# A change to a kernel

A Trainium2 kernel in raw Bass. Each change is traced through the code before it is run; then its result is given, and at the end why.

## The inputs

From the reference program:

~~~python
kernel_name = 'mk_adj_ffn_d2_adj_r2_2003b8'
~~~

The reference program's inputs, by name, type and shape:

~~~text
x: float32 [4096, 128]
adj: float32 [4096, 4096]
L0_gnn_gat_W: float32 [3, 128, 128]
L0_gnn_gat_a: float32 [3, 256, 1]
L0_gnn_edge_Wih: float32 [384, 128]
L0_gnn_edge_Whh: float32 [384, 128]
L0_gnn_edge_bih: float32 [384]
L0_gnn_edge_bhh: float32 [384]
L0_gnn_node_Wih: float32 [384, 128]
L0_gnn_node_Whh: float32 [384, 128]
L0_gnn_node_bih: float32 [384]
L0_gnn_node_bhh: float32 [384]
L0_ffn_Wr: float32 [128, 8]
L0_ffn_W1s: float32 [128, 512]
L0_ffn_b1s: float32 [512]
L0_ffn_W2s: float32 [512, 128]
L0_ffn_b2s: float32 [128]
L0_ffn_W1p: float32 [8, 128, 512]
L0_ffn_b1p: float32 [8, 512]
L0_ffn_W2p: float32 [8, 512, 128]
L0_ffn_b2p: float32 [8, 128]
L1_gnn_W1: float32 [128, 16]
L1_gnn_W2: float32 [16, 128, 128]
L1_gnn_b: float32 [16, 128]
L1_ffn_Wg: float32 [128, 8]
L1_ffn_bg: float32 [8]
L1_ffn_bias: float32 [8]
L1_ffn_W1: float32 [8, 128, 256]
L1_ffn_b1: float32 [8, 256]
L1_ffn_W2: float32 [8, 256, 128]
L1_ffn_b2: float32 [8, 128]
~~~

## The kernel

This version passes the check below. Parts that the changes do not touch are left out, as marked.

~~~python
import math
from contextlib import ExitStack
import concourse.bass as bass
from concourse import mybir
F32, BF16, FP16 = mybir.dt.float32, mybir.dt.bfloat16, mybir.dt.float16
I32, I16, F8 = mybir.dt.int32, mybir.dt.int16, mybir.dt.float8e4
BYTES = {F32: 4, BF16: 2, FP16: 2, I32: 4, I16: 2, F8: 1}
ALU = mybir.AluOpType
ACT = mybir.ActivationFunctionType
AX = mybir.AxisListType.X
ROP = bass.bass_isa.ReduceOp
ds = bass.ds
P = 128
N = 4096
NT = N // P
CH = 512
NC = N // CH
# ... lines 18 to 21 left out
CW = 1024
NW = N // CW
TS = 4
AS = 4
# ... lines 26 to 28 left out
QT = 8
LEVEL = 64
KL = 21
STEP = 55.5
SHIFT = 713.0 / 64.0
PART = KL * HEADS
# ... lines 35 to 41 left out
EPS = 1e-5
SLOPE = 0.2
K1 = 16
NE = 8
FFN0 = (9, 4)
FFN1 = (8, 2)
C_ID, C_OFF, C_ONE, C_SD, C_SC, C_KK, C_PR, C_SG, C_AV, C_ST, C_END = (
# ... lines 49 to 51 left out
def build(nc, a, out):
    with ExitStack() as ctx:
        base = (nc.sbuf_base + 63) // 64 * 64
        KB = 1024
        small = [base]
        R = base + 6 * KB
        def sb(name, shape, dt, kb=None):
            size = BYTES[dt] * math.prod(shape[1:])
            if kb is None:
                off = small[0]
                small[0] = (off + size + 63) // 64 * 64
                assert small[0] <= R
            else:
                off = R + int(kb * KB)
            return nc.alloc_sbuf_tensor_at(name, shape, dt, offset=off)
# ... lines 67 to 78 left out
        ident, offd = cst[:, C_ID:C_ID + P], cst[:, C_OFF:C_OFF + P]
# ... lines 80 to 83 left out
        mean = cst[:, C_AV:C_AV + P]
# ... lines 85 to 91 left out
        stat = sb("stat", [P, 6, NT], F32)
        zero = sb("zero", [P, CH], BF16)
        xT = sb("xT", [P, N], F32, 0)
# ... lines 95 to 102 stand in the diff
        uvr = sb("uvr", [P, NT, 6], F32, 59)
        keep = sb("keep", [P, NT * N], F8, 0)
        Ar = [sb(f"Ar{i}", [P, N], F32, 128 + 16 * i) for i in range(MS)]
# ... lines 106 to 141 left out
        KR = sb("KR", [P, HEADS, N], I16, 100)
        RD = sb("RD", [P, HEADS, RB], F32, 124)
        esP = sb("esP", [P, HEADS, N], F32, 136)
        esT = esP[:, 0, :]
# ... lines 146 to 151 stand in the diff
        gZ = [sb(f"gZ{i}", [P, CH], F32, 44 + 2 * i) for i in range(2)]
        gM = [sb(f"gM{i}", [P, CH], F32, 48 + 2 * i) for i in range(2)]
        gU = [sb(f"gU{i}", [P, CH], F32, 52 + 2 * i) for i in range(2)]
        Wr = sb("Wr", [P, NE], F32, 62.25)
# ... lines 156 to 162 left out
        fWs = [sb(f"fWs{i}", [P, 18 * KB // 4], F32, 64 + 18 * i) for i in range(2)]
        fB1 = sb("fB1", [P, 36], F32, 100)
        fB2 = sb("fB2", [P, 9], F32, 100.5)
        hTp = [sb(f"hTp{i}", [P, N], BF16, 101 + 8 * i) for i in range(2)]
# ... lines 167 to 169 left out
        fW = [[sb(f"fW{i}{j}", [P, 18 * KB // 4], BF16, 162 + 18 * i + 9 * j) for j in range(2)]
              for i in range(2)]
        hidp = [sb(f"hidp{i}", [P, 2, CW], BF16, 64 + 4 * i) for i in range(9)]
        bw2f = sb("bw2f", [P, K1 * P], F32, 64)
        bw2 = [sb(f"bw2{i}", [P, K1 * P], BF16, 72 + 4 * i) for i in range(2)]
        bw1 = sb("bw1", [P, K1], F32, 80)
        bw1b = [sb(f"bw1b{i}", [P, K1], BF16, 80.25 + .25 * i) for i in range(2)]
# ... lines 177 to 179 left out
        h3b = [sb(f"h3b{i}", [P, N], BF16, 84 + 8 * i) for i in range(2)]
        prod = [sb(f"prod{i}", [P, P, K1], F32, 100 + 8 * i) for i in range(2)]
        nodek = sb("nodek", [P, NT, K1], F32, 116)
# ... lines 183 to 188 left out
        psum = ctx.enter_context(nc.psum_tensor("psum", [P, NC, CH], F32))
        flat = psum[:, :, :].rearrange("p b c -> p (b c)")
# ... lines 191 to 197 left out
        def S(*names):
            return [sem(n) for n in names]
        cst_in, x_in, gat_in, spilled = S("cst_in", "x_in", "gat_in", "spilled")
# ... lines 201 to 207 stand in the diff
        neg_rows, neg_tot, nsign_ok, x_sum, x_in2, x_mask, x_diag = S(
            "neg_rows", "neg_tot", "nsign_ok", "x_sum", "x_in2", "x_mask", "x_diag")
        range_l, range_g, groups_ok, frac_ok, wm_ok = S(
# ... lines 211 to 224 left out
        gbr_ok, g_in, g_ps, g_gate, g_nin, g_tanh, g_new, g_scaled, g_used, dve_upd, seen = S(
            "gbr_ok", "g_in", "g_ps", "g_gate", "g_nin", "g_tanh", "g_new", "g_scaled", "g_used", "dve_upd", "seen")
        r_in, r_ps, r_sel, r_exp, r_tr, r_mk8, r_out = S(
            "r_in", "r_ps", "r_sel", "r_exp", "r_tr", "r_mk8", "r_out")
        up_done, act_done, down_done, y_used = [S(f"{n}_0", f"{n}_1") for n in
# ... lines 230 to 236 stand in the diff
            "b_x_hi", "b_x")
        l_in = S("l_in0", "l_in1", "l_in2", "l_in3")
        l_hi, l_lo, l_mm, l_add = S("l_hi", "l_lo", "l_mm", "l_add")
# ... lines 240 to 245 stand in the diff
        block = ctx.enter_context(nc.Block())
        @block.sync
        def _(sp):
            sp.dma_start(cst[:, :], a["consts"]).then_inc(cst_in, 16)
            sp.dma_start(xT[:, :], a["xT"]).then_inc(x_in, 16)
# ... lines 251 to 254 left out
            for n in range(MS, NT):
                if n == NT // 2:
                    sp.wait_ge(ln_done, 2)
                    sp.dma_start(hT_d, hT[:, :]).then_inc(spilled, 16)
# ... lines 259 to 283 left out
            sp.dma_start(hT[:, :], hT_d).then_inc(th_in, 16)
# ... lines 285 to 298 left out
            for s in range(TS):
                sp.wait_ge(t_out[s], nsign * (16 * NT // TS) + 16)
# ... lines 301 to 306 stand in the diff
            with sp.Fori(0, NRB) as rb:
                with sp.Fori(0, nsign) as sg:
# ... lines 309 to 326 left out
            def ffn_loads(k, nE, nF):
                if k == 1:
                    sp.wait_ge(l_mm, NT + 4)
                for name, tile in (("Wr", Wr[:, :]), ("rb", rb2[:, :, :]),
                                   ("W1", fWs[0][:, 0:nE * nF * P]), ("W2", fWs[1][:, 0:nE * nF * P]),
                                   ("B1", fB1[:, 0:nE * nF]), ("B2", fB2[:, 0:nE])):
# ... lines 333 to 340 left out
                def weights(q, e):
                    sp.dma_start(mB[e][:, :], mk_d[k][e, ds(q * CW, CW)].partition_broadcast(P)).then_inc(mB_in[e // 2], 16)
# ... lines 343 to 373 left out
        def _(pool):
# ... lines 375 to 396 left out
            for rb in range(NRB):
                with pool.Fori(0, nsign) as sg:
                    for lo, hi in ((0, rb * TPB), (rb * TPB, rb * TPB + TPB), (rb * TPB + TPB, NT)):
                        if lo == hi:
                            continue
                        with pool.Fori(lo // AS, hi // AS) as i:
                            for s in range(AS):
# ... lines 404 to 408 left out
                                else:
                                    pool.sem_inc(a_prep, 1)
                                pool.wait_ge(a_hi, n + 1)
                if rb > 0:
                    head_sums(rb - 1)
# ... lines 414 to 434 stand in the diff
                pool.wait_ge(b_prod_d, n + 3)
                pool.wait_ge(b_sum, n + 1)
                pool.tensor_tensor(halves[s][:, :, :], prod[s][:, :, 0:K1 // 2], prod[s][:, :, K1 // 2:],
                                   ALU.add).then_inc(b_half, 1)
            def split_x(n, s):
                hi = Xb[0][:, ds(n, 1), :].rearrange("p o f -> p (o f)")
                pool.wait_ge(b_x_hi, n + 1)
                pool.tensor_tensor(Xb[1][:, ds(n, 1), :].rearrange("p o f -> p (o f)"), xf[s][:, :], hi,
                                   ALU.subtract).then_inc(b_x, 1)
            pool.sem_inc(b_half, 2)
            pool.sem_inc(b_x, 2)
# ... lines 446 to 453 left out
        def ln_scalar(act):
# ... lines 455 to 463 left out
            def deviation(hf):
                act.wait_ge(ln_var, hf + 1)
                nc.scalar.activation(stat[:, 3, 16 * hf:16 * hf + 16], stat[:, 2, 16 * hf:16 * hf + 16],
                                     ACT.Sqrt).then_inc(ln_std, 1)
            def turned_back(hf):
                act.wait_ge(ln_back, hf + 1)
                nc.scalar.activation(hT[:, hf * N // 2:(hf + 1) * N // 2], flat[:, hf * N // 2:(hf + 1) * N // 2],
                                     ACT.Copy).then_inc(ln_done, 1)
# ... lines 472 to 479 left out
            negative(3)
            negative(4)
# ... lines 482 to 497 stand in the diff
            act.wait_ge(nsign_ok, 1)
            nsign = act.value_load(nsg[0:1, 0:1], min_val=1, max_val=2)
# ... lines 500 to 561 left out
            def gates(n, s):
                act.wait_ge(g_ps, n + 1)
                act.wait_ge(g_new, n + 1)
# ... lines 565 to 568 left out
            def candidate(n, s):
                act.wait_ge(g_nin, n + 3)
# ... lines 571 to 575 left out
                    candidate(2 * q + s, s)
# ... lines 577 to 592 stand in the diff
                    act.wait_ge(act_done[k], q * (nE * nF) + 2 + j + 1)
                    act.wait_ge(down_done[k], q * nE + (j - ring) // nF + hold + 1)
                    nc.scalar.activation(hidp[j % ring][:, 0, :], hid[j % HB][:, :],
                                         ACT.Copy).then_inc(hid_hi[k], 1)
                def hidden(q, j):
                    act.wait_ge(hid_lo[k], q * (nE * nF) + j + 1)
                    act.wait_ge(up_done[k], q * (nE * nF) + j + 1)
                    nc.scalar.activation(hid[j % HB][:, :], flat[:, j % 2 * CW:j % 2 * CW + CW], func,
                                         bias=fB1[:, j:j + 1]).then_inc(act_done[k], 1)
                    if j % 2:
                        high(q, j - 1)
                        if k == 1:
                            high(q, j)
                for j in range(HB):
                    hidden(0, j)
                act.wait_ge(r_sel, 3 * k + 2)
                nc.scalar.activation(rs[:, 3, :], rs[:, 2, :], ACT.Exp).then_inc(r_exp, 1)
                for b in range(4):
                    act.wait_ge(r_tr, 4 * k + b + 1)
                    half = N // 2 + b % 2 * (N // 4)
                    nc.scalar.activation(mk8[:, b * N // 4:(b + 1) * N // 4], flat[0:NE, half:half + N // 4],
                                         ACT.Copy).then_inc(r_mk8, 1)
                with act.Fori(0, NW - 1) as q:
                    for j in range(HB, nE * nF):
                        hidden(q, j)
                    for j in range(HB):
# ... lines 619 to 635 stand in the diff
                act.wait_ge(b_ps, n + 1)
                act.wait_ge(b_half, n + 1)
                for k in range(K1 // 2):
# ... lines 639 to 642 left out
            def high_x(n, s):
                act.wait_ge(b_sum, n + 3)
                nc.scalar.activation(Xb[0][:, ds(n, 1), :].rearrange("p o f -> p (o f)"), xf[s][:, :],
                                     ACT.Copy).then_inc(b_x_hi, 1)
# ... lines 647 to 655 left out
            with act.Fori(0, NT // 4) as i:
                for s in range(4):
# ... lines 658 to 664 stand in the diff
                for t in range(16 * hf, 16 * hf + 16):
                    last = nc.tensor.transpose(flat[:, t * P:(t + 1) * P], xT[:, t * P:(t + 1) * P], ident)
                last.then_inc(ln_turned, 1)
            for hf in range(2):
                pe.wait_ge(ln_normed, hf + 1)
# ... lines 670 to 697 stand in the diff
            pe.wait_ge(x_in, 16)
            ln_tensor(pe)
            pe.wait_ge(gat_in, 32)
            pe.wait_ge(ln_done, 2)
# ... lines 702 to 712 left out
            for b in range(2):
                nc.tensor.matmul(psum[:, b, 0:288], zero[:, 0:P], zero[:, 0:288], start=True, stop=False,
                                 skip_group_check=True)
# ... lines 716 to 737 left out
            def levels(mask, w, done):
                for q in range(NC):
                    last = nc.tensor.matmul(psum[:, q, :], w,
                                            mask(q * CH, CH), start=False, stop=False,
                                            skip_group_check=True)
                last.then_inc(done, 1)
            with pe.Fori(0, groups) as g:
                pe.wait_ge(lv_ind, 24 * g + 1)
                for q in range(NC):
                    nc.tensor.matmul(psum[:, q, :], zero[:, 0:P], zero[:, :], start=True, stop=False,
                                     skip_group_check=True)
                for t in range(NT):
                    if t % QT == 0:
                        pe.wait_ge(lv_w, 4 * g + t // QT + 1)
                        nc.tensor.matmul(psum[:, 0, 0:1], zero[:, 0:P], zero[:, 0:1], start=False, stop=False,
                                         skip_group_check=True)
# ... lines 754 to 758 left out
                nc.tensor.matmul(psum[:, 0, 0:1], zero[:, 0:P], zero[:, 0:1], start=False, stop=False,
                                 skip_group_check=True).then_inc(lv_all, 1)
# ... lines 761 to 781 left out
            def attend(rb, m, s):
# ... lines 783 to 787 left out
                for h in (HEADS, 0, 1, 2):
# ... lines 789 to 796 left out
                    hi = Ahi[s % AS][:, :] if h == HEADS else ph[s % 2][:, h, :]
                    lo = Alo[s % AS][:, :] if h == HEADS else pl[s % 2][:, h, :]
# ... lines 799 to 804 left out
            for rb in range(NRB):
                for s in range(AU):
                    attend(rb, 0, s)
# ... lines 808 to 814 stand in the diff
                for s in range(2):
                    src = (nsT, esT)[s][:, nlast(q)]
                    hh = hT[:, nlast(q)]
                    pe.wait_ge(g_nin, 2 * q + s + 1)
# ... lines 819 to 824 left out
                                         start=False, stop=True)
# ... lines 826 to 842 stand in the diff
                        j = e * nF + f
                        pe.wait_ge(act_done[k], q * (nE * nF) + j + 1)
                        for w, (x, y) in enumerate(parts):
# ... lines 846 to 850 left out
                def down(q, e):
                    pe.wait_ge(y_used[k], q * nE + e + (2 if nE % 2 and e == 0 else 1))
                    for f in range(nF):
                        j = e * nF + f
                        pe.wait_ge(hid_lo[k], q * (nE * nF) + HB + j + 1)
                        for w, (x, y) in enumerate(parts):
                            for b in range(2):
                                last = nc.tensor.matmul(psum[:, 4 + e % 2 * 2 + b, :],
                                                        fW[1][x][:, j * P:(j + 1) * P],
                                                        hidp[j % ring][:, y, b * CH:b * CH + CH],
                                                        start=(f == 0 and w == 0), stop=(f == nF - 1 and w == 2))
                    last.then_inc(down_done[k], 1)
                pe.wait_ge(r_sel, 3 * k + 1)
# ... lines 864 to 869 stand in the diff
                    last = nc.tensor.transpose(flat[0:NE, N // 2 + t % 16 * P:N // 2 + t % 16 * P + P],
                                               s1[:, t, :], ident)
# ... lines 872 to 874 left out
                with pe.Fori(0, NW - 1) as q:
                    for e in range(nE):
                        up(q + (e + lag) // nE, (e + lag) % nE)
                        down(q, e)
                for e in range(nE):
# ... lines 880 to 900 stand in the diff
                    n = 2 * i + s
# ... lines 902 to 911 left out
            pe.wait_ge(b_in, 64)
            nc.tensor.matmul(psum[:, 0, 0:P], bw1T[:, :], bb[:, :], start=True, stop=True).then_inc(b_node, 1)
            pe.wait_ge(b_node_ok, 2)
            for q in range(NC):
                nc.tensor.matmul(psum[:, q, :], wb[:, :], hT[:, q * CH:(q + 1) * CH], start=True, stop=False,
                                 skip_group_check=True)
            pe.wait_ge(b_x, NT + 2)
            pe.sem_inc(l_mm, 4)
            with pe.Fori(0, NT // 4) as i:
                for s in range(4):
# ... lines 922 to 924 left out
                    for w, mv in ((0, A4hi), (0, A4lo), (1, A4hi)):
                        for q in range(NC):
                            last = nc.tensor.matmul(psum[:, q, :], Xb[w][:, ds(n, 1), :].rearrange("p o f -> p (o f)"),
# ... lines 928 to 934 stand in the diff
            V = nc.vector
            c = Chain(dve, dve_steps)
            def inverse_root(t):
                c.link(V.reciprocal(stat[:, 4, t], stat[:, 3, t]))
                c.link(V.tensor_tensor(stat[:, 5, t], stat[:, 4, t], stat[:, 4, t], ALU.mult))
                c.link(V.tensor_tensor(stat[:, 5, t], stat[:, 5, t], stat[:, 2, t], ALU.mult))
                c.link(V.tensor_scalar(stat[:, 5, t], stat[:, 5, t], -0.5, 1.5, ALU.mult, ALU.add))
                return V.tensor_tensor(stat[:, 4, t], stat[:, 4, t], stat[:, 5, t], ALU.mult)
# ... lines 943 to 950 left out
            def ln_vector():
                def centred(hf):
                    t = slice(16 * hf, 16 * hf + 16)
                    ps = flat[:, hf * N // 2:(hf + 1) * N // 2].rearrange("p (t f) -> p t f", f=P)
                    dve.wait_ge(ln_turned, hf + 1)
                    c.link(V.tensor_reduce(stat[:, 0, t], ps, AX, ALU.add))
                    c.link(V.tensor_scalar(stat[:, 1, t], stat[:, 0, t], 1.0 / P, None, ALU.mult))
                    V.tensor_tensor(hn[:, t, :], ps, stat[:, 1, t].unsqueeze(2).to_broadcast([P, 16, P]),
                                    ALU.subtract).then_inc(ln_centred, 1)
                def variance(hf):
                    t = slice(16 * hf, 16 * hf + 16)
                    dve.wait_ge(ln_squared, hf + 1)
                    c.link(V.tensor_reduce(stat[:, 0, t], sq[:, :, :], AX, ALU.add))
                    V.tensor_scalar(stat[:, 2, t], stat[:, 0, t], 1.0 / P, EPS, ALU.mult, ALU.add).then_inc(ln_var, 1)
                def normed(hf):
                    t = slice(16 * hf, 16 * hf + 16)
                    dve.wait_ge(ln_std, hf + 1)
                    dve.wait_ge(ln_var, hf + 1)
                    dve.wait_ge(ln_centred, hf + 1)
                    c.link(inverse_root(t))
                    V.tensor_tensor(hn[:, t, :], hn[:, t, :], stat[:, 4, t].unsqueeze(2).to_broadcast([P, 16, P]),
                                    ALU.mult).then_inc(ln_normed, 1)
# ... lines 973 to 979 left out
                variance(1)
# ... lines 981 to 1005 stand in the diff
            ln_vector()
# ... lines 1007 to 1013 left out
            ps = psum[:, 1, 0:6 * NT].rearrange("p (t x) -> p t x", x=6)
# ... lines 1015 to 1090 left out
            def level_weights(l, sg, g, cap, exp, last):
                rows = QT * HEADS
# ... lines 1093 to 1100 left out
                def weighted(k):
                    th = slice(sg * NT * HEADS + k * rows, sg * NT * HEADS + (k + 1) * rows)
                    high = lw[:, QT * k:QT * k + QT, 0:PART]
# ... lines 1104 to 1119 left out
            with dve.Fori(0, groups) as g:
# ... lines 1121 to 1149 left out
                def gathered(q):
                    c_q = slice(q * CH, (q + 1) * CH)
# ... lines 1152 to 1163 left out
            with dve.Fori(0, nsign) as sg:
                def scaled(t, s):
                    dve.wait_ge(t_ps, sg * NT + t + 1)
                    dve.wait_ge(t_lo, sg * NT + t + 1)
                    V.scalar_tensor_tensor(
                        out=tf[s][:, :, :], in0=psum[:, s, :].rearrange("p (h f) -> p h f", f=P),
                        scalar=sgn[:, ds(sg, 1)],
                        in1=wm4[:, ds(sg * NT + t, 1), :].rearrange("p o h -> p (o h)").unsqueeze(2)
                        .to_broadcast([P, HEADS + 1, P]),
                        op0=ALU.mult, op1=ALU.mult).then_inc(t_mul, 1)
                def low(t, s):
                    dve.wait_ge(t_hi, sg * NT + t + 1)
                    V.tensor_tensor(tb[s][:, :, 1, :], tf[s][:, :, :], tb[s][:, :, 0, :],
                                    ALU.subtract).then_inc(t_lo, 1)
# ... lines 1178 to 1194 left out
            def weighted_parts(rb, m, s):
# ... lines 1196 to 1204 left out
                V.tensor_tensor(pl[s % 2][:, :, :], ss[s % 2][:, :, :],
                                Alo[s % AS][:, :].unsqueeze(1).to_broadcast([P, HEADS, RB]), ALU.mult).then_inc(a_pl, 1)
# ... lines 1207 to 1215 left out
            for rb in range(NRB):
# ... lines 1217 to 1219 left out
                        evacuate(rb - 1)
                with dve.Fori(1, nsign * (NT // AU)) as m:
# ... lines 1222 to 1228 stand in the diff
            dve.sem_inc(g_nin, 2)
            dve.sem_inc(g_new, 2)
            def reset(q, s, n):
                gc = Chain(dve, dve_gru, n)
                dve.wait_ge(g_new, n + 1)
# ... lines 1234 to 1237 left out
                V.tensor_tensor(gM[s][:, :], gM[s][:, :], psum[:, 4 * s + 2, :], ALU.add).then_inc(g_nin, 1)
            def update(q, s, n):
                gc = Chain(dve, dve_upd, 2 * n)
                dve.wait_ge(g_tanh, n + 1)
                dve.wait_ge(g_used, n + 1)
                gc.link(V.tensor_tensor(gU[s][:, :], hT[:, nlast(q)], gM[s][:, :], ALU.subtract))
                gc.link(V.tensor_tensor(gU[s][:, :], gU[s][:, :], gZ[s][:, :], ALU.mult))
                V.tensor_tensor(gU[s][:, :], gU[s][:, :], gM[s][:, :], ALU.add).then_inc(g_new, 1)
# ... lines 1246 to 1253 left out
            def ffn_vector(k, nE, nF):
                fsem, per = (dve_ffn0, dve_ffn1)[k], 2 * NE + (nE - NE)
                credits, hold, ring, lag = 2, (3, 4)[k], (9, 8)[k], (1, 2)[k]
# ... lines 1257 to 1268 stand in the diff
                for r, sel in enumerate((s1, s2)):
                    c.link(V.tensor_reduce(rs[:, r, :], lg[:, :, :], AX, ALU.max))
                    c.link(V.tensor_tensor(rq[:, :, :], lg[:, :, :], rs[:, r, :].unsqueeze(2).to_broadcast(T),
# ... lines 1272 to 1279 left out
                V.tensor_tensor(rs[:, 2, :], rs[:, 1, :], rs[:, 0, :], ALU.subtract).then_inc(r_sel, 1)
                dve.wait_ge(r_exp, k + 1)
                c.link(V.tensor_scalar(rs[:, 5, :], rs[:, 3, :], 1.0, None, ALU.add))
                c.link(V.reciprocal(rs[:, 6, :], rs[:, 5, :]))
                c.link(V.tensor_tensor(rs[:, 7, :], rs[:, 6, :], rs[:, 3, :], ALU.mult))
# ... lines 1285 to 1290 stand in the diff
                        dve.wait_ge(down_done[k], q * nE + (j - ring) // nF + hold + 1)
                        V.tensor_copy(hidp[j % ring][:, 0, :], hid[j % HB][:, :]).then_inc(hid_hd, 1)
                    def lo(j):
                        if k == 1:
                            dve.wait_ge(hid_hi[k], q * (nE * nF) + j + 1)
                        elif j % 2:
                            dve.wait_ge(hid_hd, q * (nE * nF // 2) + j // 2 + 1)
                        else:
                            dve.wait_ge(hid_hi[k], q * (nE * nF // 2) + j // 2 + 1)
                        V.tensor_tensor(hidp[j % ring][:, 1, :], hid[j % HB][:, :], hidp[j % ring][:, 0, :],
                                        ALU.subtract).then_inc(hid_lo[k], 1)
                    for j in range(e * nF, (e + 1) * nF, 2):
                        if k == 0:
                            hi(j + 1)
                        lo(j)
                        lo(j + 1)
                def weighted(q, e, f):
                    xq, p = xT[:, wide(q)], e - (nE - NE)
# ... lines 1309 to 1319 left out
                    dve.sem_inc(y_used[k], 1)
# ... lines 1321 to 1327 left out
                for e in range(lag):
                    high(0, e)
# ... lines 1330 to 1344 stand in the diff
            def products(n, s):
                dve.wait_ge(b_ps, n + 1)
                dve.wait_ge(b_half, n + 1)
                V.tensor_tensor(prod[s][:, :, K1 // 2:].rearrange("p f k -> p k f"),
                                psum[:, 4 * s + 2:4 * s + 4, :].rearrange("p b (k f) -> p (b k) f", f=P),
                                nodek[:, ds(n, 1), K1 // 2:].rearrange("p o k -> p (o k)").unsqueeze(2)
                                .to_broadcast([P, K1 // 2, P]), ALU.mult).then_inc(b_prod_d, 1)
# ... lines 1352 to 1363 left out
            dve.wait_ge(b_node, 2)
            V.tensor_copy(wb[:, :], psum[:, 0, 0:P]).then_inc(b_node_ok, 1)
            with dve.Fori(0, NT // 4) as i:
                for s in range(4):
                    dve.wait_ge(l_hi, 4 * i + s + 1)
                    dve.wait_ge(l_mm, 4 * i + s + 1)
                    V.tensor_tensor(A4lo[s][:, :], A4[s][:, :], A4hi[s][:, :], ALU.subtract).then_inc(l_lo, 1)
            dve.wait_ge(l_mm, NT + 4)
            for q in range(NC):
                xq = xT[:, q * CH:(q + 1) * CH]
# ... lines 1374 to 1380 stand in the diff
    import concourse.bacc as bacc
    from concourse import mybir as mb
    from concourse.bass_utils import run_bass_kernel_spmd as run
    g = {k: np.asarray(v) for k, v in inputs.items()}
# ... lines 1385 to 1395 left out
    for h in range(HEADS):
        for part in range(2):
            rows = slice(part * PART + h * KL, part * PART + (h + 1) * KL)
# ... lines 1399 to 1403 left out
    consts[:, C_KK:C_KK + KL] = np.arange(KL)
    consts[:, C_PR:C_PR + NE] = NE - np.arange(NE)
    consts[:, C_SG], consts[:, C_SG + 1] = 1, -1
# ... lines 1407 to 1412 stand in the diff
        "gatWT": g[p0 + "gat_W"].transpose(2, 0, 1).reshape(P, -1),
        "gatA": g[p0 + "gat_a"].reshape(HEADS, 2, P).transpose(2, 0, 1),
        "gruW": np.stack([g[p0 + n].T for n in ("edge_Wih", "edge_Whh", "node_Wih", "node_Whh")], 1),
        "gruB": np.stack([tiles_last(g[p0 + n], 3) for n in ("edge_bih", "edge_bhh", "node_bih", "node_bhh")], 1),
# ... lines 1417 to 1443 left out
~~~

## The check

Each version is built for the chip and then run in the instruction-level simulator with its race detector on. The run must end, and the outputs must be finite and agree with the reference within bounds. A version can fail by a data race, a semaphore race, a deadlock, NaN or inf, wrong values, a read of memory that it has not written, or a refusal by the build. The simulator fills memory that was never written with NaN and refuses most reads of bytes that still belong to an earlier tile.

## Change 1, to the kernel above

~~~diff
--- before.py
+++ after.py
@@ -95,8 +95,7 @@
         hT = sb("hT", [P, N], F32, 16)
         hn = sb("hn", [P, NT, P], F32, 32)
         sq = sb("sq", [P, NT // 2, P], F32, 48)
-        hc = sb("hc", [P, N], F32, 32)
-        sqT = [sb(f"sqT{i}", [P, CH], F32, kb) for i, kb in enumerate((48, 50, 120, 122))]
+        sqT = [sb(f"sqT{i}", [P, CH], F32, kb) for i, kb in enumerate((32, 34, 36, 38))]
         gwTt = sb("gwTt", [P, HEADS * P], F32, 56)
         ga = sb("ga", [P, HEADS, 2], F32, 58)
         wa = sb("wa", [P, 2, HEADS], F32, 58.25)
@@ -146,6 +145,7 @@
         nsT = sb("nsT", [P, N], F32, 184)
         dB = sb("dB", [P, N], F32, 104)
         gruW = sb("gruW", [P, 4, 3 * P], F32, 56)
+        centre = sb("centre", [P, P], F32, 200.75)
         gruB = sb("gruB", [P, 4, 3], F32, 62)
         gbr = sb("gbr", [P, 2, 2], F32, 62.125)
         gR = [sb(f"gR{i}", [P, CH], F32, 40 + 2 * i) for i in range(2)]
@@ -201,7 +201,7 @@
         dve_steps, dve_lv, dve_ffn0, dve_gru, dve_ffn1 = S("dve_steps", "dve_lv", "dve_ffn0", "dve_gru", "dve_ffn1")
         ln_turned, ln_centred, ln_squared, ln_var, ln_std, ln_normed, ln_back, ln_done = S(
             "ln_turned", "ln_centred", "ln_squared", "ln_var", "ln_std", "ln_normed", "ln_back", "ln_done")
-        lt_mean, lt_centred, lt_squared, lt_sum = S("lt_mean", "lt_centred", "lt_squared", "lt_sum")
+        lt_centred, lt_squared, lt_copied, lt_sum = S("lt_centred", "lt_squared", "lt_copied", "lt_sum")
         uv_ps, uv_ok = S("uv_ps", "uv_ok")
         m_in = S("m_in0", "m_in1", "m_in2", "m_in3")
         m_diag, m_mask, m_neg, m_sum = S("m_diag", "m_mask", "m_neg", "m_sum")
@@ -230,7 +230,7 @@
                                                 ("up_done", "act_done", "down_done", "y_used")]
         hid_hi, hid_lo = [S(f"{n}_0", f"{n}_1") for n in ("hid_hi", "hid_lo")]
         hid_hd, = S("hid_hd")
-        fw_hi, fh_hi, f_lo = S("fw_hi", "fh_hi", "f_lo")
+        fw_hi, fw_lo, fh_hi, f_lo = S("fw_hi", "fw_lo", "fh_hi", "f_lo")
         mB_in = S("mB_in0", "mB_in1", "mB_in2", "mB_in3")
         b_in, b_hi, b_split, b_w_lo, b_ps, b_node, b_node_ok, b_prod_a, b_prod_d, b_half, b_sum, b_x_hi, b_x = S(
             "b_in", "b_hi", "b_split", "b_w_lo", "b_ps", "b_node", "b_node_ok", "b_prod_a", "b_prod_d", "b_half", "b_sum",
@@ -240,6 +240,7 @@
         out_done, = S("out_done")
         def nlast(q):
             return ds(q * CH, CH)
+        LNB = 3
         turn = [(t + NT // 2) % NT for t in range(NT)]
         def wide(q):
             return ds(q * CW, CW)
@@ -301,6 +302,7 @@
                 sp.sem_inc(seen, 1)
             sp.dma_start(gruW[:, :, :], a["gruW"]).then_inc(g_in, 16)
             sp.dma_start(gruB[:, :, :], a["gruB"]).then_inc(g_in, 16)
+            sp.dma_start(centre[:, :], a["centre"]).then_inc(g_in, 16)
             sp.wait_ge(rden_ok, 1)
             sp.dma_start(rden_d.rearrange("i (a b) -> (i a) b", b=P), den96[:, :]).then_inc(rden_out, 16)
             sp.wait_ge(rden_out, 16)
@@ -414,21 +416,33 @@
             head_sums(NRB - 1)
             pool.wait_ge(x_in, 64)
             pool.sem_inc(g_used, 2)
-            with pool.Fori(0, NC) as q:
-                for s in range(2):
-                    n = 2 * q + s
-                    pool.wait_ge(g_new, n + 3)
-                    pool.sem_inc(seen, 1)
-                    pool.tensor_tensor(gU[s][:, :], gU[s][:, :], dB[:, nlast(q)], ALU.mult).then_inc(g_scaled, 1)
-                    pool.wait_ge(g_scaled, n + 1)
-                    pool.wait_ge(g_used, n + 2)
-                    pool.sem_inc(seen, 1)
-                    pool.tensor_tensor(xT[:, nlast(q)], xT[:, nlast(q)], gU[s][:, :], ALU.add).then_inc(g_used, 1)
+            def weighted_in(lo, hi):
+                with pool.Fori(lo, hi) as q:
+                    for s in range(2):
+                        n = 2 * q + s
+                        pool.wait_ge(g_new, n + 3)
+                        pool.sem_inc(seen, 1)
+                        pool.tensor_tensor(gU[s][:, :], gU[s][:, :], dB[:, nlast(q)], ALU.mult).then_inc(g_scaled, 1)
+                        pool.wait_ge(g_scaled, n + 1)
+                        pool.wait_ge(g_used, n + 2)
+                        pool.sem_inc(seen, 1)
+                        pool.tensor_tensor(xT[:, nlast(q)], xT[:, nlast(q)], gU[s][:, :], ALU.add).then_inc(g_used, 1)
+            half = FFN0[0] * FFN0[1] * P // 2
+            weighted_in(0, 3)
+            pool.wait_ge(r_in, 96)
+            pool.tensor_copy(fW[0][0][:, 0:2 * half], fWs[0][:, 0:2 * half]).then_inc(fw_hi, 1)
+            weighted_in(3, 5)
+            pool.wait_ge(fw_hi, 1)
+            pool.tensor_tensor(fW[0][1][:, 0:half], fWs[0][:, 0:half], fW[0][0][:, 0:half], ALU.subtract).then_inc(fw_lo, 1)
+            weighted_in(5, 7)
+            pool.tensor_tensor(fW[0][1][:, half:2 * half], fWs[0][:, half:2 * half], fW[0][0][:, half:2 * half],
+                               ALU.subtract).then_inc(fw_lo, 1)
+            weighted_in(7, NC)
             def bilinear_weights():
                 pool.wait_ge(b_hi, 1)
+                pool.tensor_tensor(bw1b[1][:, :], bw1[:, :], bw1b[0][:, :], ALU.subtract).then_inc(b_w_lo, 1)
+                pool.wait_ge(b_hi, 5)
                 pool.tensor_tensor(bw2[1][:, :], bw2f[:, :], bw2[0][:, :], ALU.subtract).then_inc(b_w_lo, 1)
-                pool.wait_ge(b_hi, 2)
-                pool.tensor_tensor(bw1b[1][:, :], bw1[:, :], bw1b[0][:, :], ALU.subtract).then_inc(b_w_lo, 1)
             bilinear_weights()
             def halve(n, s):
                 pool.wait_ge(b_prod_a, n + 3)
@@ -482,16 +496,24 @@
             turned_back(1)
             for n in range(5, NT):
                 negative(n)
-        def lt_scalar(act, k, between=lambda: None):
-            for q in range(NC):
+        def lt_scalar(act, k, high):
+            def squared(q):
                 act.wait_ge(lt_centred, NC * k + q + 1)
                 if q >= 4:
                     act.wait_ge(lt_sum, NC * k + q - 3)
-                nc.scalar.activation(sqT[q % 4][:, :], hc[:, q * CH:(q + 1) * CH],
-                                     ACT.Square).then_inc(lt_squared, 1)
-            between()
-            act.wait_ge(ln_var, 3 + k)
-            nc.scalar.activation(stat[:, 3, :], stat[:, 2, :], ACT.Sqrt).then_inc(ln_std, 1)
+                nc.scalar.activation(sqT[q % 4][:, :], psum[:, q % LNB, :], ACT.Square).then_inc(lt_squared, 1)
+                nc.scalar.activation(hT[:, q * CH:(q + 1) * CH], psum[:, q % LNB, :], ACT.Copy).then_inc(lt_copied, 1)
+            for b in range(NC // 2):
+                squared(2 * b)
+                squared(2 * b + 1)
+                act.wait_ge(ln_var, 3 + 4 * k + b)
+                nc.scalar.activation(stat[:, 3, 8 * b:8 * b + 8], stat[:, 2, 8 * b:8 * b + 8],
+                                     ACT.Sqrt).then_inc(ln_std, 1)
+                if b:
+                    high(2 * b - 2)
+                    high(2 * b - 1)
+            high(NC - 2)
+            high(NC - 1)
         @block.scalar
         def _(act):
             ln_scalar(act)
@@ -577,16 +599,22 @@
             gates(2 * NC - 1, 1)
             candidate(2 * NC - 2, 0)
             candidate(2 * NC - 1, 1)
-            def ffn_weights(k, nE, nF):
-                act.wait_ge(r_in, 96 * (k + 1))
-                for i in range(2):
-                    nc.scalar.activation(fW[i][0][:, 0:nE * nF * P], fWs[i][:, 0:nE * nF * P],
+            def ffn_rows(k, nE, nF):
+                half = nE * nF * P // 2
+                def weights(i, p):
+                    act.wait_ge(r_in, 96 * (k + 1))
+                    nc.scalar.activation(fW[i][0][:, p * half:(p + 1) * half], fWs[i][:, p * half:(p + 1) * half],
                                          ACT.Copy).then_inc(fw_hi, 1)
-            def ffn_scalar(k, nE, nF, func):
-                for q in range(NC):
+                def high(q):
                     act.wait_ge(ln_done, 3 + NC * 2 * k + q)
                     nc.scalar.activation(hTp[0][:, q * CH:(q + 1) * CH], hT[:, q * CH:(q + 1) * CH],
                                          ACT.Copy).then_inc(fh_hi, 1)
+                    if k == 1 and q in (2, 3):
+                        weights(0, q - 2)
+                    if q in (4, 5):
+                        weights(1, q - 4)
+                return high
+            def ffn_scalar(k, nE, nF, func):
                 act.sem_inc(act_done[k], 2)
                 ring, hold = (9, 8)[k], (3, 4)[k]
                 def high(q, j):
@@ -619,17 +647,18 @@
                         hidden(q + 1, j)
                 for j in range(HB, nE * nF):
                     hidden(NW - 1, j)
-            ffn_weights(0, *FFN0)
-            lt_scalar(act, 0)
+            lt_scalar(act, 0, ffn_rows(0, *FFN0))
             ffn_scalar(0, *FFN0, ACT.Gelu)
-            lt_scalar(act, 1)
-            act.wait_ge(b_in, 64)
-            nc.scalar.activation(bw2[0][:, :], bw2f[:, :], ACT.Copy).then_inc(b_hi, 1)
-            nc.scalar.activation(bw1b[0][:, :], bw1[:, :], ACT.Copy).then_inc(b_hi, 1)
-            for q in range(NC):
+            def bilinear_rows(q):
+                if q == 0:
+                    act.wait_ge(b_in, 64)
+                    nc.scalar.activation(bw1b[0][:, :], bw1[:, :], ACT.Copy).then_inc(b_hi, 1)
                 act.wait_ge(ln_done, 3 + NC + q)
                 nc.scalar.activation(h3b[0][:, q * CH:(q + 1) * CH], hT[:, q * CH:(q + 1) * CH],
                                      ACT.Copy).then_inc(b_hi, 1)
+                if q == 2:
+                    nc.scalar.activation(bw2[0][:, :], bw2f[:, :], ACT.Copy).then_inc(b_hi, 1)
+            lt_scalar(act, 1, bilinear_rows)
             act.wait_ge(b_node_ok, 1)
             act.sem_inc(b_prod_a, 2)
             def scaled_products(n, s):
@@ -658,7 +687,7 @@
                     act.wait_ge(l_in[s], i * 16 + 16)
                     act.wait_ge(l_mm, 4 * i + s + 1)
                     nc.scalar.activation(A4hi[s][:, :], A4[s][:, :], ACT.Copy).then_inc(l_hi, 1)
-            lt_scalar(act, 2, lambda: ffn_weights(1, *FFN1))
+            lt_scalar(act, 2, ffn_rows(1, *FFN1))
             ffn_scalar(1, *FFN1, ACT.Relu)
         def ln_tensor(pe):
             for hf in range(2):
@@ -670,28 +699,47 @@
                 for t in range(16 * hf, 16 * hf + 16):
                     last = nc.tensor.transpose(flat[:, t * P:(t + 1) * P], hn[:, t, :], ident)
                 last.then_inc(ln_back, 1)
-        def lt_tensor(pe, k):
-            for q in range(NC):
-                if k == 0:
-                    pe.wait_ge(g_nin, 2 * NC + (1 if q < 4 else 2))
-                    pe.wait_ge(g_used, 2 * q + 4)
-                if k == 2:
-                    pe.wait_ge(l_add, q + 1)
-                nc.tensor.matmul(psum[:, q, :], mean, xT[:, q * CH:(q + 1) * CH], start=True,
-                                 stop=True).then_inc(lt_mean, 1)
-            for q in range(NC):
+        def lt_tensor(pe, k, ready, banks, rows):
+            def centred(q):
+                ready(q)
+                if q >= LNB:
+                    pe.wait_ge(lt_copied, NC * k + q - LNB + 1)
+                nc.tensor.matmul(psum[:, q % LNB, :], centre[:, :], xT[:, q * CH:(q + 1) * CH], start=True,
+                                 stop=True).then_inc(lt_centred, 1)
+            def variance(q):
                 pe.wait_ge(lt_squared, NC * k + q + 1)
+                if q == 0:
+                    banks()
+                if q % 2 == 0 and q:
+                    pe.wait_ge(ln_var, 2 + 4 * k + q // 2)
                 for t in range(4):
-                    last = nc.tensor.matmul(psum[:, 0, 4 * q + t:4 * q + t + 1], sqT[q % 4][:, t * P:(t + 1) * P],
+                    last = nc.tensor.matmul(psum[:, 7, 4 * q + t:4 * q + t + 1], sqT[q % 4][:, t * P:(t + 1) * P],
                                             mean[:, 0:1], start=(q == 0 and t == 0), stop=True,
                                             skip_group_check=True)
                 last.then_inc(lt_sum, 1)
-            pe.wait_ge(ln_normed, 3 + k)
-            for t in range(NT):
-                last = nc.tensor.transpose(flat[:, t * P:(t + 1) * P], stat[:, 4, t:t + 1].to_broadcast([P, P]),
-                                           ident)
-                if t % 4 == 3:
-                    last.then_inc(ln_back, 1)
+            def spread(q):
+                pe.wait_ge(ln_normed, 3 + 4 * k + q // 2)
+                if q >= LNB:
+                    pe.wait_ge(ln_done, 2 + NC * k + q - LNB + 1)
+                for t in range(4 * q, 4 * q + 4):
+                    last = nc.tensor.transpose(psum[:, 4 + q % LNB, t % 4 * P:t % 4 * P + P],
+                                               stat[:, 4, t:t + 1].to_broadcast([P, P]), ident)
+                last.then_inc(ln_back, 1)
+            centred(0)
+            centred(1)
+            for b in range(NC // 2):
+                variance(2 * b)
+                variance(2 * b + 1)
+                if 2 * b + 2 < NC:
+                    centred(2 * b + 2)
+                    centred(2 * b + 3)
+                if b:
+                    rows(2 * b - 2)
+                    rows(2 * b - 1)
+                spread(2 * b)
+                spread(2 * b + 1)
+            rows(NC - 2)
+            rows(NC - 1)
         @block.tensor
         def _(pe):
             pe.wait_ge(cst_in, 16)
@@ -808,7 +856,7 @@
                 with pe.Fori(1, nsign * (NT // AU)) as m:
                     for s in range(AU):
                         attend(rb, m, s)
-            pe.wait_ge(g_in, 32)
+            pe.wait_ge(g_in, 48)
             pe.wait_ge(ns_out, 2 * NRB)
             pe.wait_ge(es_out, HEADS * NRB)
             with pe.Fori(0, NC) as q:
@@ -826,17 +874,23 @@
                     nc.tensor.matmul(psum[:, 4 * s + 2, :], gruW[:, 2 * s, 2 * P:], src, start=True, stop=True)
                     nc.tensor.matmul(psum[:, 4 * s + 3, :], gruW[:, 2 * s + 1, 2 * P:], hh, start=True,
                                      stop=True).then_inc(g_ps, 1)
+            def routed(k):
+                def rows(q):
+                    if q == 0:
+                        pe.wait_ge(r_in, 96 * (k + 1))
+                    pe.wait_ge(ln_done, 3 + NC * 2 * k + q)
+                    for t in range(4 * q, 4 * q + 4):
+                        last = nc.tensor.matmul(psum[:, 3, NE * t:NE * t + NE], hT[:, t * P:(t + 1) * P], Wr[:, :],
+                                                start=(t == 0), stop=True, skip_group_check=True)
+                    if q == NC - 1:
+                        last.then_inc(r_ps, 1)
+                return rows
             def ffn_tensor(k, nE, nF):
                 ring, hold, lag = (9, 8)[k], (3, 4)[k], (1, 2)[k]
-                pe.wait_ge(r_in, 96 * (k + 1))
-                for t in range(NT):
-                    if t % 4 == 0:
-                        pe.wait_ge(ln_done, 3 + NC * 2 * k + t // 4)
-                    last = nc.tensor.matmul(psum[:, 0, NE * t:NE * t + NE], hT[:, t * P:(t + 1) * P], Wr[:, :],
-                                            start=(t == 0), stop=True, skip_group_check=True)
-                last.then_inc(r_ps, 1)
                 pe.sem_inc(down_done[k], hold)
-                pe.wait_ge(f_lo, (NC + 2) * (k + 1))
+                pe.wait_ge(f_lo, (NC + 1) * k + NC + k)
+                if k == 0:
+                    pe.wait_ge(fw_lo, 2)
                 parts = ((0, 0), (0, 1), (1, 0))
                 def up(q, e):
                     for f in range(nF):
@@ -864,6 +918,7 @@
                 for e in range(lag):
                     up(0, e)
                 pe.wait_ge(r_sel, 3 * k + 3)
+                pe.wait_ge(f_lo, (NC + 1) * k + NC + k + 1)
                 for t in range(NT):
                     if t in (16, 24):
                         pe.wait_ge(r_mk8, 4 * k + t // 8 - 1)
@@ -880,21 +935,29 @@
                     if e + lag < nE:
                         up(NW - 1, e + lag)
                     down(NW - 1, e)
-            lt_tensor(pe, 0)
+            def updated(q):
+                if q == 0:
+                    pe.wait_ge(g_nin, 2 * NC + 1)
+                pe.wait_ge(g_used, 2 * q + 4)
+            lt_tensor(pe, 0, updated, lambda: pe.wait_ge(g_nin, 2 * NC + 2), routed(0))
             ffn_tensor(0, *FFN0)
-            pe.wait_ge(y_used[0], NW * FFN0[0] + 2)
-            pe.wait_ge(dve_ffn0, NW * (2 * NE + 1))
-            lt_tensor(pe, 1)
+            def weighed(q):
+                if q == 0:
+                    pe.wait_ge(y_used[0], NW * FFN0[0] + 2)
+                    pe.wait_ge(dve_ffn0, NW * (2 * NE + 1))
+            def nodes(q):
+                if q == 0:
+                    pe.wait_ge(b_w_lo, 1)
+                pe.wait_ge(b_split, q + 1)
+                for t in range(4 * q, 4 * q + 4):
+                    for w, (x, y) in enumerate(((0, 0), (0, 1), (1, 0))):
+                        last = nc.tensor.matmul(psum[:, 3, K1 * t:K1 * t + K1], h3b[x][:, t * P:(t + 1) * P],
+                                                bw1b[y][:, :], start=(t == 0 and w == 0), stop=True,
+                                                skip_group_check=True)
+                if q == NC - 1:
+                    last.then_inc(b_node, 1)
+            lt_tensor(pe, 1, weighed, lambda: None, nodes)
             pe.wait_ge(b_w_lo, 2)
-            for t in range(NT):
-                if t % 4 == 0:
-                    pe.wait_ge(b_split, t // 4 + 1)
-                    pe.wait_ge(ln_done, 2 + 2 * NC)
-                for w, (x, y) in enumerate(((0, 0), (0, 1), (1, 0))):
-                    last = nc.tensor.matmul(psum[:, 0, K1 * t:K1 * t + K1], h3b[x][:, t * P:(t + 1) * P],
-                                            bw1b[y][:, :], start=(t == 0 and w == 0), stop=True,
-                                            skip_group_check=True)
-            last.then_inc(b_node, 1)
             pe.wait_ge(b_node_ok, 1)
             with pe.Fori(0, NT // 2) as i:
                 for s in range(2):
@@ -928,7 +991,7 @@
                                                     mv[s][:, q * CH:(q + 1) * CH], start=False, stop=False,
                                                     skip_group_check=True)
                     last.then_inc(l_mm, 1)
-            lt_tensor(pe, 2)
+            lt_tensor(pe, 2, lambda q: pe.wait_ge(l_add, q + 1), lambda: pe.wait_ge(l_add, NC), routed(1))
             ffn_tensor(1, *FFN1)
         @block.vector
         def _(dve):
@@ -981,25 +1044,29 @@
                 mask(3)
                 normed(1)
                 mask(4)
-            def low_weights(k, nE, nF):
-                for i in range(2):
-                    dve.wait_ge(fw_hi, 2 * k + i + 1)
-                    V.tensor_tensor(fW[i][1][:, 0:nE * nF * P], fWs[i][:, 0:nE * nF * P],
-                                    fW[i][0][:, 0:nE * nF * P], ALU.subtract).then_inc(f_lo, 1)
-            def lt_vector(k, between=lambda: None):
-                for q in range(NC):
-                    xq = slice(q * CH, (q + 1) * CH)
-                    dve.wait_ge(lt_mean, NC * k + q + 1)
-                    V.tensor_tensor(hc[:, xq], xT[:, xq], psum[:, q, :], ALU.subtract).then_inc(lt_centred, 1)
-                between()
-                dve.wait_ge(lt_sum, NC * (k + 1))
-                V.tensor_scalar(stat[:, 2, :], psum[:, 0, 0:NT], EPS, None, ALU.add).then_inc(ln_var, 1)
-                dve.wait_ge(ln_std, 3 + k)
-                inverse_root(slice(0, NT)).then_inc(ln_normed, 1)
-                for q in range(NC):
-                    xq = slice(q * CH, (q + 1) * CH)
+            def low_weights(k, nE, nF, i):
+                dve.wait_ge(fw_hi, 3 + 2 * (k + i - (k == 0)))
+                V.tensor_tensor(fW[i][1][:, 0:nE * nF * P], fWs[i][:, 0:nE * nF * P],
+                                fW[i][0][:, 0:nE * nF * P], ALU.subtract).then_inc(f_lo, 1)
+            def lt_vector(k, low):
+                def scaled(q):
                     dve.wait_ge(ln_back, 3 + NC * k + q)
-                    V.tensor_tensor(hT[:, xq], hc[:, xq], psum[:, q, :], ALU.mult).then_inc(ln_done, 1)
+                    dve.wait_ge(lt_copied, NC * k + q + 1)
+                    V.tensor_tensor(hT[:, q * CH:(q + 1) * CH], hT[:, q * CH:(q + 1) * CH], psum[:, 4 + q % LNB, :],
+                                    ALU.mult).then_inc(ln_done, 1)
+                for b in range(NC // 2):
+                    dve.wait_ge(lt_sum, NC * k + 2 * b + 2)
+                    V.tensor_scalar(stat[:, 2, 8 * b:8 * b + 8], psum[:, 7, 8 * b:8 * b + 8], EPS, None,
+                                    ALU.add).then_inc(ln_var, 1)
+                    if b:
+                        low(2 * b - 2)
+                        low(2 * b - 1)
+                    dve.wait_ge(ln_std, 3 + 4 * k + b)
+                    inverse_root(slice(8 * b, 8 * b + 8)).then_inc(ln_normed, 1)
+                    scaled(2 * b)
+                    scaled(2 * b + 1)
+                low(NC - 2)
+                low(NC - 1)
             dve.wait_ge(cst_in, 16)
             c.link(V.memset(zero[:, :], 0.0))
             c.link(V.tensor_copy(selC[:, :], selCf))
@@ -1222,7 +1289,7 @@
                     for s in range(AU):
                         weighted_parts(rb, m, s)
             evacuate(NRB - 1)
-            dve.wait_ge(g_in, 32)
+            dve.wait_ge(g_in, 48)
             for s in range(2):
                 V.tensor_tensor(gbr[:, s, :], gruB[:, 2 * s, 0:2], gruB[:, 2 * s + 1, 0:2],
                                 ALU.add).then_inc(gbr_ok, 1)
@@ -1257,12 +1324,8 @@
                 T = [P, NT, NE]
                 dve.sem_inc(y_used[k], credits)
                 dve.sem_inc(hid_lo[k], HB)
-                for q in range(NC):
-                    c_q = slice(q * CH, (q + 1) * CH)
-                    dve.wait_ge(fh_hi, NC * k + q + 1)
-                    V.tensor_tensor(hTp[1][:, c_q], hT[:, c_q], hTp[0][:, c_q], ALU.subtract).then_inc(f_lo, 1)
                 dve.wait_ge(r_ps, k + 1)
-                ps = psum[:, 0, 0:NT * NE].rearrange("p (t e) -> p t e", e=NE)
+                ps = psum[:, 3, 0:NT * NE].rearrange("p (t e) -> p t e", e=NE)
                 V.tensor_tensor(lg[:, :, :], ps, rb2[:, 0, :].unsqueeze(1).to_broadcast(T), ALU.add).then_inc(r_sel, 1)
                 dve.wait_ge(r_sel, 3 * k + 1)
                 c.link(V.tensor_tensor(lg[:, :, :], lg[:, :, :], rb2[:, 1, :].unsqueeze(1).to_broadcast(T), ALU.add))
@@ -1285,6 +1348,7 @@
                 c.link(V.tensor_tensor(s1[:, :, :], s1[:, :, :], rs[:, 6, :].unsqueeze(2).to_broadcast(T), ALU.mult))
                 c.link(V.tensor_tensor(s2[:, :, :], s2[:, :, :], rs[:, 7, :].unsqueeze(2).to_broadcast(T), ALU.mult))
                 V.tensor_tensor(s1[:, :, :], s1[:, :, :], s2[:, :, :], ALU.add).then_inc(r_sel, 1)
+                low_weights(k, nE, nF, 1)
                 def high(q, e):
                     def hi(j):
                         dve.wait_ge(act_done[k], q * (nE * nF) + 2 + j + 1)
@@ -1330,15 +1394,23 @@
                 with dve.Fori(0, NW - 1) as q:
                     chunk(q, True)
                 chunk(NW - 1, False)
-            lt_vector(0, lambda: low_weights(0, *FFN0))
+            def ffn_low(k, weights=lambda: None):
+                def low(q):
+                    c_q = slice(q * CH, (q + 1) * CH)
+                    dve.wait_ge(fh_hi, NC * k + q + 1)
+                    V.tensor_tensor(hTp[1][:, c_q], hT[:, c_q], hTp[0][:, c_q], ALU.subtract).then_inc(f_lo, 1)
+                    if q == 4:
+                        weights()
+                return low
+            def bilinear_low(q):
+                c_q = slice(q * CH, (q + 1) * CH)
+                dve.wait_ge(b_hi, q + 2 + (q > 2))
+                V.tensor_tensor(h3b[1][:, c_q], hT[:, c_q], h3b[0][:, c_q], ALU.subtract).then_inc(b_split, 1)
+            lt_vector(0, ffn_low(0))
             ffn_vector(0, *FFN0)
-            lt_vector(1)
-            for q in range(NC):
-                c_q = slice(q * CH, (q + 1) * CH)
-                dve.wait_ge(b_hi, q + 3)
-                V.tensor_tensor(h3b[1][:, c_q], hT[:, c_q], h3b[0][:, c_q], ALU.subtract).then_inc(b_split, 1)
+            lt_vector(1, bilinear_low)
             dve.wait_ge(b_node, 1)
-            V.tensor_copy(nodek[:, :, :], psum[:, 0, :].rearrange("p (t k) -> p t k", k=K1)).then_inc(b_node_ok, 1)
+            V.tensor_copy(nodek[:, :, :], psum[:, 3, :].rearrange("p (t k) -> p t k", k=K1)).then_inc(b_node_ok, 1)
             dve.wait_ge(b_node_ok, 1)
             dve.sem_inc(b_prod_d, 2)
             dve.sem_inc(b_sum, 2)
@@ -1374,7 +1446,7 @@
                 V.scalar_tensor_tensor(out=xq, in0=psum[:, q, :], scalar=0.0, in1=xq, op0=ALU.max,
                                        op1=ALU.add).then_inc(l_add, 1)
             dve.wait_ge(l_add, NC)
-            lt_vector(2, lambda: low_weights(1, *FFN1))
+            lt_vector(2, ffn_low(1, lambda: low_weights(1, *FFN1, 0)))
             ffn_vector(1, *FFN1)
 def kernel(**inputs):
     import numpy as np
@@ -1407,6 +1479,7 @@
     p0, p1, q0, q1 = "L0_gnn_", "L0_ffn_", "L1_gnn_", "L1_ffn_"
     arrays = {
         "consts": consts,
+        "centre": (np.eye(P) - 1 / P).astype(np.float32),
         "xT": g["x"].T,
         "adjT": g["adj"].T,
         "gatW": g[p0 + "gat_W"].transpose(1, 0, 2).reshape(P, -1),
~~~

### Trace

1. Hunks in order.
 - `hc` goes. `sqT` moves to 32, 34, 36, 38. `centre` (512 B) is added at 200.75.
 - `lt_mean` goes. `lt_copied` and `fw_lo` are new, and `LNB = 3`.
 - SP loads `centre` on `g_in`, so the PE and DVE waits rise from 32 to 48.
 - Pool splits the GRU weighting loop and builds `fW[0][*]` for FFN0. The `bw1b` and `bw2` order is swapped.
 - ACT squares and copies PSUM banks 0-2 into `hT`, takes roots per pair of chunks, and interleaves `high`.
 - PE centres by matmul in banks 0-2, puts variances in bank 7, spreads in banks 4-6, and puts logits or nodes in bank 3.
 - DVE scales `hT` in place and interleaves `low`. `low_weights(...,1)` moves behind routing.
 - The host adds `"centre"`.

2. Arithmetic. `centre` is I − 1/P, which is symmetric, so `centre.T @ xT` is x minus its partition mean. The square of that times `mean[:, 0:1]` gives the variance as before. `hT` then holds the centred value times the spread root. The values agree with the old formula.

3. Counters, from the bases left by the first layer norm (`ln_var`, `ln_std`, `ln_normed`, `ln_back`, `ln_done` all at 2).
 - Pair b of norm k raises `ln_var` to 3+4k+b, and ACT waits for that.
 - `ln_std` and `ln_normed` follow the same form, with `q // 2` for b in `spread`.
 - `ln_back` and `ln_done` reach 3+NC·k+q. FFN `high` uses NC·2·k, which is 0 for norm 0 and 16 for norm 2. The bilinear one uses 3+NC+q for norm 1.

4. Do the waits cycle?
 - PE issues centred 0 and 1, and variance 0 and 1 after ACT's squares. Centred 2 is free, and centred 3 waits for copied 0. Then come spread 0 and 1.
 - DVE at b=0 needs lt_sum 2, gives `ln_var`, and gets `ln_std` from ACT, which has done only squared 0 and 1. `scaled(0)` needs spread 0.
 - At b=1, variance 2 waits for ln_var 3. DVE gives ln_var 4, then `low(0)` waits for ACT's `high(0)`, which needs only ln_var 4 and ln_done 3.
 - PE's `rows(0)` in norm 1 waits for b_split 1, which follows that `low(0)`. Variance 3 is already issued.
 - At b=3, `high(4)` needs `scaled(4)`, done at b=2. The tail runs `high`, `low` and `rows` 6 and 7. No cycle appears.

5. PSUM reuse.
 - Centred q reuses bank q%3 after lt_copied 8k+q-2, which is copy q-3. Its square was already awaited in `variance(q-3)`.
 - Bank 7: `variance(2)` waits for ln_var 3+4k, so DVE's read is over. PE and DVE do not meet there, as the Trainium skill's "PSUM — Partial Sum Buffer" requires for one bank and quadrant.
 - Spread q reuses bank 4+q%3 after `scaled(q-3)`.
 - In banks 7 and 3 only the first matmul has `start=True`. Later columns find cleared bits and overwrite, and the three node products accumulate in their own columns.

6. Bank entry per norm.
 - Norm 0 writes bank 0 after g_nin 17 (reset 14), so DVE's reads of banks 2 and 3 are done. Banks 4-7 wait for g_nin 18 through `banks()`.
 - ACT's gate reads in banks 0 and 1 rest on left-out lines, but the removed code wrote those banks under this same wait.
 - Norm 1 waits for all `y_used`. Norm 2 waits for l_add q+1 and then NC.

7. Can `hTp` overwrite `dB` while Pool still multiplies? `dB` is 104-120, with chunk c at 104+2c. `hTp[1]` chunk q is at 109+q.
 - `low(0)` and `low(1)` cover 109-111, which is dB chunks 2 and 3. They follow lt_sum 4, hence centred 3, hence g_used 10, so chunks 0-3 are consumed.
 - `low(2)` and `low(3)` hit chunks 3 and 4 after centred 5. Later ones follow centred 7.
 - `high(3)` to `high(7)` cover 104-109, chunks 0-2, and follow centred 5 or later. Closed by `pe.wait_ge(g_used, 2 * q + 4)`.

8. `hT` writes by ACT in norm 0. Chunk q follows g_used 2q+4, which follows g_new for both updates of q, the last DVE readers. GRU matmuls precede in PE order, and the skill's "TensorE: Matmul & The Clock Gate" says matmuls complete in program order.

9. Early weights. Pool writes `fW[0][*]` at 162-180 during the GRU.
 - Visible readers are `nsT` (184-200) and `esT` (136-152), both disjoint. `esP` heads 1 and 2 are last read by Pool's own `head_sums`, which come before `weighted_in(0, 3)` and its waits on `g_scaled`.
 - `fW[1][0]` (180-189) crosses `nsT`, but ACT writes it at `high(4)`, after centred 7 and so after all GRU matmuls.
 - Could `pool.wait_ge(r_in, 96)` hang? Ahead of its `r_in` loads `ffn_loads` waits only for k == 1. Its call site is left out.

10. `fw_hi`: Pool 1, ACT 2 and 3, then 4 to 7 in FFN1. `low_weights` waits for 3, then 5, then 7. Pool's wait for 1 cannot be met by ACT, since ACT's first increment needs Pool's last chunk.
 `f_lo`: 8 for `hTp`, 9 with the second weight. In FFN1, 9+8+1=18, then 19. PE waits for 8, 9, 18, 19, with fw_lo 2 for Pool's half.

11. Does `hidp` (64-100) overwrite `fWs[1]` (82-100) before the delayed `low_weights(...,1)` reads it?
 - ACT runs HB hidden tiles before waiting for `r_sel`. PE supplies only lag·nF = 4 `up` results before needing r_sel 3k+3, so HB cannot exceed 4 in code that ran.
 - The early writes are hidp 0-3, at 64-80. `fWs[0]` (64-82) is finished by fw_lo 2 or f_lo 18 before `up`.
 - Further `hidden` calls follow r_tr, and PE transposes only after f_lo 9 or 19. That closes it.

12. Bilinear. `b_hi`: bw1b 1, rows 0-2 at 2-4, bw2 5, rows 3-7 at 6-10. DVE waits for q+2+(q>2), which gives 2, 3, 4, 6 to 10. Pool waits for 1 and 5, PE for b_w_lo 1 and then 2. `nodek` is read from bank 3 before `b_node_ok`, so the next writer is held.

13. Same-engine reads. DVE `inverse_root` reads stat row 2 after ln_std, which implies ln_var. `low` reads `hT` after fh_hi, which implies ln_done. Pool's subtract follows fw_hi 1.

14. Space. `centre` ends at R+201.25, which is base plus 207.25 KiB against about 208 KiB. In bytes that is 212224 plus base against 212992, leaving 768 for base. `nc.sbuf_base` and the tiles near 200 are unseen, so this stays open. `sqT` sits inside the old `hc` range, and all its writes follow the same gates.

15. Weighing. No printed line shows a fault. The riskiest new access is `low(q)` over `dB`, closed by the `g_used` wait ahead of centring. Remaining doubt lies in unseen neighbours of `centre` and in SP's load order. The forecast is a pass.

Verdict before the run: it passes the check (chance of passing: 80 in 100).

### Result

The version passed the check. It also gave the right result on a Trainium2 chip.

## Why change 1 passed

A near version failed with a data race:

~~~text
PsumBankConflict: PSUM bank conflict (core 0): PE WRITE(psum) and the earlier DVE READ(psum) both use PSUM bank 7, partitions 0-31, and nothing orders them: the earlier instruction is DVE instruction #1231 and engine PE is only synchronized with DVE instructions through #1230.
[cut]
~~~

From that version to this one:

~~~diff
--- before.py
+++ after.py
@@ -992,5 +992,5 @@
                                                     skip_group_check=True)
                     last.then_inc(l_mm, 1)
-            lt_tensor(pe, 2, lambda q: pe.wait_ge(l_add, q + 1), lambda: pe.wait_ge(l_add, 7), routed(1))
+            lt_tensor(pe, 2, lambda q: pe.wait_ge(l_add, q + 1), lambda: pe.wait_ge(l_add, NC), routed(1))
             ffn_tensor(1, *FFN1)
         @block.vector
~~~

The tightest place is PE's entry into bank 7 in the third norm. DVE's closing layer-add loop reads `in0=psum[:, q, :]` for q = 0 to 7 and raises `l_add` once per read, so the bank 7 read is done only at 8. `variance(0)` writes `psum[:, 7, ...]` early. Before it, PE has issued only `centred(0)` and `centred(1)`, which need `l_add` 1 and 2, and `lt_squared` proves nothing later.

The line that holds is `lambda: pe.wait_ge(l_add, NC)`, run by `banks()` at q == 0. The near version had 7 there, one read short. Its message fits: PE WRITE against DVE READ in bank 7, with DVE known through #1230 while the read is #1231, likely the q = 7 add.

Banks 4 to 6 need no more than this: `spread` waits for `ln_normed`, which DVE raises after its own `dve.wait_ge(l_add, NC)`. The kernel before the change wrote bank q only after `l_add` q + 1, and its variance columns lay in bank 0. The deciding rule, that two engines must not touch one PSUM bank and quadrant unordered, stands in the skill page on PSUM, and the message enforces it.

The trace in hindsight. The forecast was right. Step 6 decided it: "Norm 2 waits for l_add q+1 and then NC" is the line the near version lacked by one, though the step does not spell out that the eighth add is the bank 7 read. The 768 bytes left open in step 14 are settled as to fit, since the build accepted the kernel. Step 9's doubt over the `ffn_loads` call is settled as to a hang by the finished run. Step 6 on the gate reads and step 11 on `HB` rested on left-out lines, both inferred from the earlier passing kernel.

To carry over. When a reduction moves to a PSUM bank that an earlier loop on another engine still reads, count that loop's increments up to the read of exactly that bank, and check that the writer waits for that count before its first write.
